# A change to a kernel

A Trainium2 kernel in raw Bass. Each change is traced through the code before it is run; then its result is given, and at the end why.

## The inputs

The reference program's inputs, by name, type and shape:

~~~text
x: int32 [8, 1024]
L0_tok_embed_table: float32 [256, 128]
L0_tok_conv_w: float32 [128, 8, 2]
L0_tok_proj_w: float32 [64, 128]
L0_tok_proj_b: float32 [64]
L0_attn_W_ih_0: float32 [256, 64]
L0_attn_W_hh_0: float32 [256, 256]
L0_attn_b_ih_0: float32 [256]
L0_attn_b_hh_0: float32 [256]
L0_attn_W_ih_1: float32 [256, 256]
L0_attn_W_hh_1: float32 [256, 256]
L0_attn_b_ih_1: float32 [256]
L0_attn_b_hh_1: float32 [256]
L0_attn_fc_w: float32 [64, 256]
L0_attn_fc_b: float32 [64]
L0_ffn_attention_mask: float32 [8, 1, 1, 1024]
L0_ffn_wr: float32 [64, 1]
L0_ffn_br: float32 [1]
L0_ffn_w1: float32 [64, 256]
L0_ffn_b1: float32 [256]
L0_ffn_w2: float32 [256, 64]
L0_ffn_b2: float32 [64]
L1_attn_Wk1: float32 [64, 64]
L1_attn_bk1: float32 [64]
L1_attn_Wk2: float32 [64, 64]
L1_attn_bk2: float32 [64]
L1_attn_Wq1: float32 [64, 64]
L1_attn_bq1: float32 [64]
L1_attn_Wq2: float32 [64, 64]
L1_attn_bq2: float32 [64]
L1_attn_Wv: float32 [64, 64]
L1_attn_bv: float32 [64]
L1_attn_ln_w: float32 [64]
L1_attn_ln_b: float32 [64]
L1_attn_Wo: float32 [64, 64]
L1_attn_bo: float32 [64]
L1_ffn_Wg: float32 [64, 8]
L1_ffn_bg: float32 [8]
L1_ffn_bias: float32 [8]
L1_ffn_W1: float32 [8, 64, 128]
L1_ffn_b1: float32 [8, 128]
L1_ffn_W2: float32 [8, 128, 64]
L1_ffn_b2: float32 [8, 64]
~~~

## The kernel

This version passes the check below. Parts that the changes do not touch are left out, as marked.

~~~python
from contextlib import ExitStack
import numpy as np
import concourse.bass as bass
from concourse import mybir
ALU = mybir.AluOpType
ACT = mybir.ActivationFunctionType
F32 = mybir.dt.float32
F16 = mybir.dt.float16
BF16 = mybir.dt.bfloat16
I32 = mybir.dt.int32
AX = mybir.AxisListType
RMAX = bass.bass_isa.ReduceOp.max
P = 128
KEEP = 511
B, T = 8, 1024
D = 64
H = 256
KH = H // P
TT = T // P
# ... lines 20 to 28 stand in the diff
W_FF1, W_KQ1, W_V, W_G, W_E1, W_WR, W_END = W_AT = 0, 256, 384, 448, 456, 1480, 1481
S_L0, S_L1, S_FC, S_TAB, S_FF1, S_KQ1, S_V, S_G, S_E1, S_WR, S_END = range(11)
OPEN = 1
NORMS = 5
class Chain:
    def __init__(self, eng, sem):
        self.eng, self.sem, self.base, self.n, self.i, self.per = eng, sem, 0, 0, None, 0
    def __call__(self, ins):
        ins.then_inc(self.sem, 1)
        self.n += 1
        at = self.base + self.n
        self.eng.wait_ge(self.sem, at if self.i is None else self.i * self.per + at)
    def loop(self, i, per):
        self.base, self.n, self.i, self.per = self.base + self.n, 0, i, per
    def end(self, count):
        assert self.n == self.per, (self.n, self.per)
        self.base, self.n, self.i = self.base + self.per * count, 0, None
def build(nc, a, out):
    with ExitStack() as ctx:
        def sb(name, shape, dt=F32):
            return ctx.enter_context(nc.sbuf_tensor(name, shape, dt))
# ... lines 50 to 58 stand in the diff
        pick = sb("pick", [P, NT])
        xt = sb("xt", [P, B * T], F16)
        xr = sb("xr", [P, T, B], F16)
        states = sb("states", [P, KH, T, 2, B], F16)
        eye = sb("eye", [P, P])
        eye16 = sb("eye16", [P, P], F16)
        wx = [sb(f"wx{i}", [P, W_END], F16) for i in range(2)]
        whh_hi = [sb(f"whh{l}_hi", [P, KH, H], F16) for l in range(2)]
        whh_lo = [sb(f"whh{l}_lo", [P, KH, H], F16) for l in range(2)]
        wih1_hi = sb("wih1_hi", [P, KH, H], F16)
        wih1_lo = sb("wih1_lo", [P, KH, H], F16)
        wfc_hi = sb("wfc_hi", [P, KH, D], F16)
        wfc_lo = sb("wfc_lo", [P, KH, D], F16)
        wih0_hi = sb("wih0_hi", [P, H], F16)
        wih0_lo = sb("wih0_lo", [P, H], F16)
        bias = sb("bias", [P, 2 * H + 2 * D], BF16)
        B_O, B_V = 2 * H, 2 * H + D
        warm = sb("warm", [P, 1])
        ones = sb("ones", [P, P], BF16)
# ... lines 78 to 88 left out
        xs = sb("xs", [P, TT, 2, D], F16)
        nhalf = sb("nhalf", [P, TT])
        start = sb("start", [1, 64])
        s_w = [sem(f"group{i}_loaded") for i in range(3)]
        s_ids = [sem(f"ids_loaded{i}") for i in range(4)]
        s_out = sem("out_written")
        dve_chain, act_chain, pool_chain = sem("dve_order"), sem("act_order"), sem("pool_order")
        s_mx = sem("largest_weights")
        s_mxa = sem("largest_weights_all")
        s_tab = sem("table_summed")
        s_tabw = sem("table_split")
        s_prep = sem("weights_ready")
        s_pinit = sem("pool_constants")
        s_oh = sem("onehot_ready")
        s_conv = sem("conv_summed")
        s_relu = sem("conv_relu")
        s_proj = sem("proj_summed")
        s_projr = sem("proj_read")
# ... lines 107 to 112 stand in the diff
        s_lo = [sem("state0_low"), sem("state1_low")]
        s_kept = [sem("even_block_kept"), sem("odd_block_kept")]
        s_big = sem("wide_weights_split")
        s_fc = sem("fc_summed")
        s_fcr = sem("fc_read")
        s_fcb = sem("pool_tail")
        s_ff, s_g, s_y, s_yc, s_yt, s_ytr, s_rw = (
            sem(n) for n in ("ff_hidden", "ff_gelu", "ff_summed", "ff_copied", "ff_turned", "ff_kept", "router_summed"))
        s_wr, s_wt, s_wtc, s_wdram, s_wall, s_enough, s_digit = (
            sem(n) for n in ("router_ready", "router_turned", "router_copied", "router_in_dram", "router_spread",
                             "enough_above", "digit_counted"))
        s_thr, s_thr_all, s_above, s_counted = (
            sem(n) for n in ("threshold", "threshold_spread", "above_ready", "above_counted"))
        s_kq, s_kqg, s_ph, s_th, s_thr_r, s_v, s_vr = (
            sem(n) for n in ("kq_hidden", "kq_gelu", "kq_phase", "kq_tanh", "phase_kept", "values_summed", "values_kept"))
        s_phk, s_phi, s_s, s_sm, s_k, s_kt, s_st, s_mem, s_att, s_rt = (
            sem(n) for n in ("key_phasors", "phasors", "scores", "scores_masked", "keys_turned", "keys_copied",
                             "memory_added", "memory_summed", "attention_summed", "attention_kept"))
        s_nt, s_ntc, s_wo, s_wor = (sem(n) for n in ("att_turned", "att_scaled", "att_projected", "att_added"))
        s_gt, s_lg, s_rank, s_lm, s_ex, s_cp, s_ct, s_ctc = (
            sem(n) for n in ("gates_summed", "gates_biased", "gates_compared", "gates_shifted", "gates_exp", "weights_split", "weights_turned",
                             "weights_copied"))
        s_hid, s_r, s_c, s_gp, s_moe, s_moec, s_moet, s_fin = (
            sem(n) for n in ("expert_hidden", "expert_relu", "expert_weight", "expert_weighted", "experts_summed",
                             "experts_copied", "experts_turned", "sequence_done"))
        opened = (*s_hi, *s_lo, s_tr, s_xt, s_xs, s_proj, s_projr, s_relu, s_conv, s_fcr, s_y, s_yt, s_yc,
# ... lines 139 to 142 left out
        ffw2 = sb("ffw2", [P, KH, D])
# ... lines 144 to 149 left out
        sel16 = sb("sel16", [P, NE, P], F16)
# ... lines 151 to 160 left out
        def tmp(name, shape, dt=F32):
            return ph.enter_context(nc.sbuf_tensor(name, shape, dt))
        space = states[:, :, :, :, :].rearrange("p k t s b -> p (k t s b)")
        hi_space, lo_space = space[:, 0:KH * T * B], space[:, KH * T * B:2 * KH * T * B].bitcast(F32)
        big = lo_space[:, 0:W_END]
        rest = lo_space[:, W_END:2 * W_END]
        wrec = lo_space[:, 2 * W_END:2 * W_END + 3 * KH * H].rearrange("p (i k h) -> p i k h", i=3, k=KH)
        wfc = tmp("wfc", [P, KH, D])
        wih0 = tmp("wih0", [P, H])
        brec = tmp("brec", [P, 4, H])
        bsum = tmp("bsum", [P, 2 * H + 2 * D])
        bpart = tmp("bpart", [P, 2 * H + 2 * D], BF16)
        embt = tmp("embt", [P, VOC])
        wconv = tmp("wconv", [P, 2, P])
        tab = [tmp(f"tab{i}", [P, 2, 2, P], F16) for i in range(2)]
        wproj = tmp("wproj", [P, D])
        bproj = tmp("bproj", [P, D])
        vid = tmp("vid", [P, 2])
# ... lines 179 to 186 stand in the diff
            [(wrec[:, :, :, :], a["wrec"]), (wfc[:, :, :], a["wfc"]), (wih0[:, :], a["wih0"]),
             (wproj[:, :], a["wproj"]), (bproj[:, :], a["proj_b"].partition_broadcast(P)),
             (fcb[:, :], a["fc_b"].partition_broadcast(P)), (eye16[:, :], a["eye16"]),
             (brec[:, :, :].rearrange("p a h -> p (a h)"), a["brec"].partition_broadcast(P)),
             (bsum[:, B_O:B_O + 2 * D], a["bov"].partition_broadcast(P))],
            [(big[:, :], a["wx"]), (gate_bias[:, :], a["gb"].partition_broadcast(P)),
             (col[:, :], a["col"]), (ebias[:, :], a["ebias"]), (ffw2[:, :, :], a["ffw2"]), (wkq2[:, :], a["wkq2"]),
# ... lines 194 to 204 left out
        def norm_centre(dve, link, q=0):
            link(dve.reduce_sum(stats[q][:, 0, :], curs[q][:, :, :], AX.X))
            link(dve.tensor_scalar(stats[q][:, 1, :], stats[q][:, 0, :], 1.0 / D, None, ALU.mult))
            dve.tensor_tensor(xc[q][:, :, :], curs[q][:, :, :], spread(stats[q][:, 1, :]),
                              ALU.subtract).then_inc(s_xc, 1)
        def norm_variance(dve, link, k, q=0):
            dve.wait_ge(s_sq, k + 1)
            link(dve.reduce_sum(stats[q][:, 2, :], sq[:, :, :], AX.X))
            dve.tensor_scalar(stats[q][:, 3, :], stats[q][:, 2, :], 1.0 / D, EPS, ALU.mult, ALU.add).then_inc(s_var, 1)
# ... lines 214 to 225 left out
        def norm_low(dve, k):
            dve.wait_ge(s_xh, k + 1)
            dve.tensor_tensor(xs[:, :, 1, :], nrm[:, :, :], xs[:, :, 0, :], ALU.subtract).then_inc(s_xs, 1)
# ... lines 229 to 234 left out
        def norm_turn(pe, dst, k):
            pe.wait_ge(s_xs, OPEN + k + 1)
            pe.wait_ge(s_xt, OPEN + k)
            for t in range(TT):
                mm = pe.transpose(dst.bitcast(F16)[:, t * P:(t + 1) * P],
                                  xs[:, t, :, :].rearrange("p a d -> p (a d)"), eye16[:, :])
            mm.then_inc(s_tr, 1)
# ... lines 242 to 331 stand in the diff
        vv = xr[:, :, :].rearrange("p t b -> p (t b)").bitcast(F32).rearrange("p (n d) -> p n d", d=D)
        gel = tmp("gel", [P, 2, KH, 512])
        yt = tmp("yt", [P, 512])
        th = tmp("th", [P, 2, 512])
        turns = tmp("turns", [P, 512])
        whole = tmp("whole", [P, 512])
# ... lines 338 to 341 left out
        above, equal, before, offs = (lo2[:, 1700 + 64 * i:1764 + 64 * i] for i in range(4))
# ... lines 343 to 347 left out
        gp = tmp("gp", [P, 2, 2, 512])
# ... lines 349 to 352 left out
        lg, gex = tmp("lg", [P, TT, NE]), tmp("gex", [P, TT, NE])
        gdiff = tmp("gdiff", [P, TT, NE, NE])
        grank, gsel, gc, gleft = (tmp(n, [P, TT, NE]) for n in ("grank", "gsel", "gc", "gleft"))
        cp = tmp("cp", [P, TT, P], F16)
        ct = tmp("ct", [P, T], F16)
        gr = gel
        def attention(eng, step, link=None, links=0):
            for n in (-1, 0):
                step(n, n)
            with eng.Fori(0, (B - 4) // 2) as j:
                if link:
                    link.loop(j, links)
                for n in (1, 2):
                    step(n, j * 2 + n)
                if link:
                    link.end((B - 4) // 2)
            for n in range(B - 3, B + 1):
                step(n, n)
        def experts(eng, gate_part, weights, expert, finish, link=None, links=0, before=NE):
# ... lines 372 to 374 left out
            with eng.Fori(0, B - 1) as b:
# ... lines 376 to 390 left out
        def in_pairs_first(eng, step, link=None, links=0):
            with eng.Fori(0, B // 2 - 1) as j:
                if link:
                    link.loop(j, links)
                for n in range(2):
                    step(n, j * 2 + n)
                if link:
                    link.end(B // 2 - 1)
            for n in (B - 2, B - 1):
                step(n, n)
        def in_pairs(eng, step):
            step(0, 0)
            with eng.Fori(0, B // 2 - 1) as j:
                for n in (1, 2):
                    step(n, j * 2 + n)
            step(B - 1, B - 1)
# ... lines 407 to 409 left out
        block = ctx.enter_context(nc.Block())
        @block.sync
        def _(sp):
            for g in range(3):
                for dst, src in loads[g]:
                    sp.dma_start(dst, src).then_inc(s_w[g], 16)
                for i in ((0,), (1, 2, 3), ())[g]:
                    sp.dma_start(ids[:, 2 * i:2 * i + 2, :],
                                 a["x"][2 * i:2 * i + 2, :].partition_broadcast(P)).then_inc(s_ids[i], 16)
            keep_states(sp)
            sp.wait_ge(s_wtc, 1)
            sp.dma_start(router_dram.rearrange("b (t p) -> (b t) p", p=P), wt[0:NT, :]).then_inc(s_wdram, 16)
            sp.wait_ge(s_wdram, 16)
            for b in range(B):
                sp.dma_start(wall[b * 16:b * 16 + 16, :],
                             router_dram[b:b + 1, :].partition_broadcast(16)).then_inc(s_wall, 16)
            for b in range(B):
                sp.wait_ge(s_fin, OPEN + b + 1)
                sp.dma_start(out[b].rearrange("(t p) d -> p t d", p=P),
                             res[:, b * TT:(b + 1) * TT, :]).then_inc(s_out, 16)
            sp.wait_ge(s_out, 16 * B)
        @block.gpsimd
        def _(pool):
            for i, s in enumerate(opened):
# ... lines 434 to 440 stand in the diff
            pool.memset(stat[:, 5, 7:8], 0.0).then_inc(s_pinit, 1)
            pool.memset(ones32[:, :], 1.0).then_inc(s_pinit, 1)
            pool.wait_ge(s_pinit, 8)
            pool.wait_ge(s_mx, 1)
            pool.partition_all_reduce(stat[:, 6, 0:4], stat[:, 5, 0:4], P, RMAX).then_inc(s_mxa, 1)
            link = Chain(pool, pool_chain)
            def split_rows(a, z):
                for part in range(3):
                    link(pool.tensor_copy(bpart[:, a:z], bsum[:, a:z]))
                    link(pool.tensor_copy(bias[32 * part:32 * part + 1, a:z], bpart[32 * part:32 * part + 1, a:z]))
                    if part < 2:
                        link(pool.tensor_tensor(bsum[:, a:z], bsum[:, a:z], bpart[:, a:z], ALU.subtract))
# ... lines 453 to 456 left out
            for l in range(2):
                own = bsum[:, l * H:(l + 1) * H]
                link(pool.tensor_tensor(own, brec[:, 2 * l, :], brec[:, 2 * l + 1, :], ALU.add))
                scaled(own, l)
            split_rows(0, 2 * H)
# ... lines 462 to 464 left out
            def split3(parts, src, left):
                link(pool.tensor_copy(parts[0], src))
                link(pool.tensor_tensor(left, src, parts[0], ALU.subtract))
                link(pool.tensor_copy(parts[1], left))
                link(pool.tensor_tensor(left, left, parts[1], ALU.subtract))
# ... lines 470 to 476 left out
            link(pool.tensor_copy(wx[0][:, :], big[:, :]))
            link(pool.tensor_tensor(wx[1][:, :], big[:, :], wx[0][:, :], ALU.subtract))
            scaled(bsum[:, B_V:B_V + D], S_V)
            split_rows(2 * H, 2 * H + 2 * D)
            split3([eb2p[:, i, :] for i in range(3)], eb2[:, :], rest[:, 0:D])
            link(pool.tensor_copy(sel16[:, :, :], self32[:, :, :]))
# ... lines 483 to 489 stand in the diff
                for q in range(2):
                    norm_rstd(pool, B + j * 2 + q, q)
            with pool.Fori(0, 2 * B) as n:
                norm_rstd(pool, 2 * B + n)
            with pool.Fori(0, B) as b:
                norm_rstd(pool, 4 * B + b)
                pool.wait_ge(s_lg, b + 1)
                pool.tensor_tensor(gdiff[:, :, :, :], lg[:, :, :].unsqueeze(2).to_broadcast([P, TT, NE, NE]),
                                   lg[:, :, :].unsqueeze(3).to_broadcast([P, TT, NE, NE]),
                                   ALU.subtract).then_inc(s_rank, 1)
        @block.scalar
        def _(act):
# ... lines 502 to 506 left out
            act.wait_ge(s_pinit, 8)
            act.wait_ge(s_prep, 1)
            def load_scale(i):
                r = act.alloc_register(f"rescale{i}")
                act.reg_load(r, inv[0:1, i:i + 1].bitcast(I32))
                return r
            rescale = [load_scale(S_L0), load_scale(S_L1)]
# ... lines 514 to 518 left out
            def time_major(b):
                norm_copy(act, xr[:, :, bass.ds(b, 1)].rearrange("p t b -> p (t b)"), bank[3], b)
            table(ACT.Tanh)
            rectify(0)
            with act.Fori(0, B - 1) as b:
                norm_square(act, b)
                rectify(b + 1)
                norm_high(act, b, b)
                time_major(b)
# ... lines 528 to 534 stand in the diff
            table(ACT.Gelu_apprx_tanh)
            def step(s, b):
                if s < B - 1:
                    norm_square(act, B + b + 1, (s + 1) % 2)
                norm_high(act, B + b, B + b)
                norm_copy(act, xt[:, bass.ds(b * T, T)], bank[1], B + b)
            norm_square(act, B, 0)
            in_pairs_first(act, step)
            act.wait_ge(s_wt, 1)
            act.activation(wt[0:NT, :], bank[6][0:NT, P:2 * P], ACT.Copy).then_inc(s_wtc, 1)
            def ff_gelu(q, b, half, first):
                for m in range(KH):
                    act.wait_ge(s_ff, b * 4 + half * 2 + m + 1)
                    if not first:
                        act.wait_ge(s_y, OPEN + b - 1)
                    act.activation((gel, gp)[q][:, half, m, :], bank[2 + m][:, :], ACT.Gelu_apprx_tanh,
                                   bias=column(FF_B1 + m), scale=unscale[S_FF1]).then_inc(s_g, 1)
            def step(s, b):
                if s < B - 1:
                    ff_gelu((s + 1) % 2, b + 1, 0, s == 0)
                act.wait_ge(s_y, OPEN + b + 1)
                if s > 0:
                    act.wait_ge(s_yt, OPEN + b)
                act.activation(yt[:, :], bank[4][:, :], ACT.Identity, bias=column(FF_B2)).then_inc(s_yc, 1)
                if s < B - 1:
                    ff_gelu((s + 1) % 2, b + 1, 1, s == 0)
            for half in range(2):
                ff_gelu(0, 0, half, True)
            in_pairs(act, step)
            table(ACT.Gelu)
            def phase_gelu(b, half):
                act.wait_ge(s_kq, b * 2 + half + 1)
                act.wait_ge(s_ph, OPEN + b * 2 + half)
                act.activation(gel[:, half, 0, :], bank[2][:, :], ACT.Gelu, bias=column(KQ_B1),
                               scale=unscale[S_KQ1]).then_inc(s_kqg, 1)
            def phase_tanh(b, half):
                act.wait_ge(s_ph, OPEN + b * 2 + half + 1)
                act.wait_ge(s_thr_r, OPEN + b * 2)
                act.activation(th[:, half, :], bank[4][:, :], ACT.Tanh, bias=column(KQ_B2)).then_inc(s_th, 1)
            def turn_next(b):
                norm_copy(act, xt[:, bass.ds(b * T, T)], bank[1], 2 * B + b)
            def phases(b, more):
# ... lines 577 to 582 left out
                act.activation(vv[:, span(b), :], tokens(bank[6][:, :]), ACT.Identity,
                               scale=unscale[S_V]).then_inc(s_vr, 1)
# ... lines 585 to 597 left out
            def key_phasors(q, b):
# ... lines 599 to 601 left out
                act.activation(phk[0:D, q, :], rabs[0:D, :], ACT.Sin, bias=col[0:D, QUARTER:QUARTER + 1], scale=-TWO_PI)
                act.activation(phk[D:P, q, :], rph[0:D, bass.ds(b * T, T)], ACT.Sin, scale=TWO_PI).then_inc(s_phk, 1)
            def query_phasors(q, b):
                act.activation(phq[0:D, q, :], rabs[D:P, :], ACT.Sin, bias=col[D:P, QUARTER:QUARTER + 1], scale=-TWO_PI)
                act.activation(phq[D:P, q, :], rph[D:P, bass.ds(b * T, T)], ACT.Sin, scale=TWO_PI).then_inc(s_phi, 1)
            def step(s, b):
                if 1 <= s:
                    norm_square(act, 3 * B + b - 1)
                if s < B - 1:
                    for half in range(2):
                        act.wait_ge(s_k, b * 2 + half + 3)
                        if s >= 0 and half == 0:
                            act.wait_ge(s_st, b + 1)
                        act.activation(kt[:, half * 4:half * 4 + 4, :].rearrange("p t k -> p (t k)"),
                                       bank[half][:, :], ACT.Copy).then_inc(s_kt, 1)
                if s < 0:
                    key_phasors(1, 1)
                    query_phasors(1, 1)
                if 0 <= s < B - 2:
                    act.wait_ge(s_s, b * 2 + 2)
                    key_phasors(s % 2, b + 2)
                if 1 <= s:
                    act.wait_ge(s_nt, b)
                    if s >= 2:
                        act.wait_ge(s_wo, b - 1)
                    act.activation(ntb[:, :], bank[6][:, :], ACT.Identity, bias=column(LN_B),
                                   scale=column(LN_W)).then_inc(s_ntc, 1)
                if 0 <= s < B - 2:
                    act.wait_ge(s_att, b + 1)
                    query_phasors(s % 2, b + 2)
            key_phasors(0, 0)
            query_phasors(0, 0)
            attention(act, step)
            def gate_part(b, e):
                if e == 1:
                    norm_square(act, 4 * B + b)
                elif e == 3:
                    norm_high(act, 4 * B + b, 3 * B + b)
                elif e == 4:
                    norm_copy(act, xt[:, bass.ds(b * T, T)], bank[3], 3 * B + b)
                elif e == 6:
                    act.wait_ge(s_lm, OPEN + b + 1)
                    act.activation(gex[:, :, :], gc[:, :, :], ACT.Exp).then_inc(s_ex, 1)
            def weights(b):
                act.wait_ge(s_ct, OPEN + b + 1)
                act.wait_ge(s_c, OPEN + b * 16)
                act.activation(ct[:, :], bank[3].bitcast(F16)[:, 0:T], ACT.Copy).then_inc(s_ctc, 1)
            def expert(b, e):
                for half in range(2):
# ... lines 651 to 653 left out
                    act.activation(gr[:, e % 2, half, :], bank[4 + half][:, :], ACT.Relu,
                                   bias=ebias[:, e:e + 1], scale=unscale[S_E1]).then_inc(s_r, 1)
# ... lines 656 to 661 left out
        @block.tensor
        def _(pe):
            pe.wait_ge(s_w[0], 16 * len(loads[0]))
            pe.wait_ge(s_tabw, 1)
            for v in range(2):
                for tap in range(2):
                    mm = pe.matmul(bank[0][:, (v * 2 + tap) * P:(v * 2 + tap + 1) * P],
                                   embt[:, v * P:(v + 1) * P], wconv[:, tap, :], start=True, stop=True,
                                   skip_group_check=True)
            mm.then_inc(s_tab, 1)
            def convolve(q, b):
                pe.wait_ge(s_oh, b + 1)
                for half in range(2):
# ... lines 675 to 677 left out
                    for v in range(2):
                        for tap in range(2):
                            for part in range(2):
                                n += 1
                                mm = pe.matmul(bank[half][:, :], tab[part][:, v, tap, :],
# ... lines 683 to 685 left out
            def project0(b):
                pe.wait_ge(s_relu, OPEN + b * 2 + 2)
                pe.wait_ge(s_projr, OPEN + b)
                for t in range(TT):
                    mm = pe.matmul(bank[2][:, t * D:(t + 1) * D], relu[:, t // 4, (t % 4) * P:(t % 4 + 1) * P],
                                   wproj[:, :], start=True, stop=True, skip_group_check=True)
# ... lines 692 to 698 left out
                    project0(j * 2 + q + 1)
                    norm_turn(pe, bank[3], j * 2 + q)
            convolve(1, B - 1)
            project0(B - 1)
            norm_turn(pe, bank[3], B - 2)
            norm_turn(pe, bank[3], B - 1)
# ... lines 705 to 715 stand in the diff
                    pe.wait_ge(s_fcr, OPEN + b - 1)
                for t in range(TT):
                    n = 0
                    for w, part in ((wfc_hi, 0), (wfc_lo, 0), (wfc_hi, 1)):
                        for k in range(KH):
                            n += 1
                            mm = pe.matmul(bank[q * 7][:, t * D:(t + 1) * D],
                                           states[:, k, t * P:(t + 1) * P, part, bass.ds(b, 1)].rearrange(
                                               "p t b -> p (t b)"), w[:, k, :],
                                           start=(n == 1), stop=(n == 6), skip_group_check=True)
                mm.then_inc(s_fc, 1)
            def on_norm(dst, w0, width, b, half):
                for part in range(2):
                    mm = pe.matmul(dst, wx[part][:, w0:w0 + width], xt[:, bass.ds(b * T + half * 512, 512)],
                                   start=(part == 0), stop=(part == 1), skip_group_check=True)
                return mm
            def on_norm_tokens(bnk, w0, width, b, row=None):
                if row is not None:
                    row_bias(bnk, row)
                for t in range(TT):
                    for part in range(2):
                        mm = pe.matmul(bnk[:, t * width:(t + 1) * width], xt[:, bass.ds(b * T + t * P, P)],
                                       wx[part][:, w0:w0 + width], start=(row is None and part == 0),
                                       stop=(part == 1), skip_group_check=True)
                return mm
            def row_bias(bnk, at):
                pe.matmul(bnk[:, :].rearrange("p (t d) -> p t d", d=D), ones[:, :],
                          bias[:, at:at + D].unsqueeze(1).to_broadcast([P, TT, D]), start=True, stop=False,
                          skip_group_check=True)
            def router(b):
                pe.wait_ge(s_xt, OPEN + B + b + 1)
                for t in range(TT):
                    for part in range(2):
                        mm = pe.matmul(bank[6][:, bass.ds(b * TT + t, 1)], xt[:, bass.ds(b * T + t * P, P)],
                                       wx[part][:, W_WR:W_WR + 1], start=(part == 0), stop=(part == 1),
                                       skip_group_check=True)
                mm.then_inc(s_rw, 1)
            def step(s, b):
                if s < B - 2:
                    fc(s % 2, b + 2)
                norm_turn(pe, bank[1], B + b)
                router(b)
            fc(0, 0)
            fc(1, 1)
            in_pairs_first(pe, step)
            pe.wait_ge(s_wr, 1)
            pe.transpose(bank[6][0:NT, P:2 * P], wr[:, :], eye[:, :]).then_inc(s_wt, 1)
            def ff_hidden(b, half):
                for m in range(KH):
# ... lines 765 to 767 left out
            def step(s, b):
                if s < B - 1:
                    ff_hidden(b + 1, 0)
                pe.wait_ge(s_g, OPEN + b * 4 + 4)
                if s > 0:
                    pe.wait_ge(s_yc, OPEN + b)
                for m in range(KH):
                    for half in range(2):
                        mm = pe.matmul(bank[4][half * D:(half + 1) * D, :], ffw2[:, m, :],
                                       (gel, gp)[s % 2][:, half, m, :],
                                       start=(m == 0), stop=(m == KH - 1), skip_group_check=True)
                mm.then_inc(s_y, 1)
                if s < B - 1:
                    ff_hidden(b + 1, 1)
                pe.wait_ge(s_yc, OPEN + b + 1)
                if s > 0:
                    pe.wait_ge(s_ytr, OPEN + b)
                for i in range(4):
                    mm = pe.transpose(bank[5][:, i * P:(i + 1) * P], yt[:, i * P:(i + 1) * P], eye[:, :])
                mm.then_inc(s_yt, 1)
                if s > 0:
                    count_digit(b - 1)
# ... lines 790 to 794 left out
            in_pairs(pe, step)
# ... lines 796 to 799 left out
            pe.matmul(bank[0][:, 64:64 + B], ones32[:, :], sum8, start=True, stop=True, skip_group_check=True)
            pe.matmul(bank[0][:, 128:192], trix[:, :], equal, start=True, stop=True, skip_group_check=True)
            pe.matmul(bank[0][:, 192:256], ones32[:, :], equal, start=True, stop=True,
                      skip_group_check=True).then_inc(s_counted, 1)
# ... lines 804 to 822 left out
            def scores(q, b, first):
                pe.wait_ge(s_phi, b + 1)
                for half in range(2):
                    if not first:
# ... lines 827 to 831 left out
                for half in range(2):
                    if not first:
                        pe.wait_ge(s_sm, b * 2 + half - 1)
                    for i in range(4):
                        t = half * 4 + i
                        mm = pe.matmul(bank[2 + half][:, i * P:(i + 1) * P], phk[:, q, t * P:(t + 1) * P],
                                       phq[:, q, t * P:(t + 1) * P], start=True, stop=True, skip_group_check=True)
                    mm.then_inc(s_s, 1)
            def memory(b, first):
                pe.wait_ge(s_kt, b * 2 + 2)
                if not first:
                    pe.wait_ge(s_mem, b)
                for t in range(TT - 1):
                    mm = pe.matmul(bank[4][:, t * D:(t + 1) * D], kt[:, t, :], values(b, t), start=True, stop=True,
                                   skip_group_check=True)
                mm.then_inc(s_st, 1)
            def read(q, b, first):
                pe.wait_ge(s_sm, b * 2 + 2)
                pe.wait_ge(s_mem, b + 1)
                if not first:
                    pe.wait_ge(s_rt, b)
                for t in range(TT):
                    mm = pe.matmul(bank[5][:, t * D:(t + 1) * D], sm[:, q, t, :], values(b, t),
                                   start=True, stop=(t == 0), skip_group_check=True)
                    if t:
                        mm = pe.matmul(bank[5][:, t * D:(t + 1) * D], phq[:, q, t * P:(t + 1) * P], mem[:, t, :],
                                       start=False, stop=True, skip_group_check=True)
                mm.then_inc(s_att, 1)
            def step(s, b):
                if s < B - 1:
                    scores((s + 1) % 2, b + 1, s < 0)
                if 0 <= s < B:
                    read(s % 2, b, s == 0)
                if s < B - 1:
                    memory(b + 1, s < 0)
                if 1 <= s:
                    pe.wait_ge(s_nrm, 3 * B + b)
                    for i in range(4):
                        mm = pe.transpose(bank[6][:, i * P:(i + 1) * P],
                                          nrm[:, 2 * i:2 * i + 2, :].rearrange("p t d -> p (t d)"), eye[:, :])
                    mm.then_inc(s_nt, 1)
                    pe.wait_ge(s_ntc, b)
                    if s >= 2:
                        pe.wait_ge(s_wor, b - 1)
                    row_bias(bank[7], B_O)
                    for i in range(4):
                        mm = pe.matmul(bank[7][:, i * P:(i + 1) * P], ntb[:, i * P:(i + 1) * P], wobd[:, :],
                                       start=False, stop=True, skip_group_check=True)
                    mm.then_inc(s_wo, 1)
            attention(pe, step)
            pe.wait_ge(s_wor, B)
            def gate_part(b, e):
                if e == 3:
                    norm_turn(pe, bank[3], 3 * B + b)
                elif e == 4:
# ... lines 887 to 889 left out
            def weights(b):
                pe.wait_ge(s_cp, b + 1)
                pe.wait_ge(s_xt, OPEN + 3 * B + b + 1)
                for t in range(TT):
                    mm = pe.transpose(bank[3].bitcast(F16)[:, t * P:(t + 1) * P], cp[:, t, :], eye16[:, :])
# ... lines 895 to 898 left out
            def second(b, e):
                for half in range(2):
                    pe.wait_ge(s_gp, OPEN + b * 16 + e * 2 + half + 1)
                    mm = pe.matmul(bank[2][half * D:(half + 1) * D, :], ew2[:, e, :], gp[:, e % 2, half, :],
                                   start=False, stop=(e == NE - 1), skip_group_check=True)
# ... lines 904 to 911 left out
            def expert(b, e):
                if e == 0:
# ... lines 914 to 917 left out
                    for part in range(3):
                        for half in range(2):
                            pe.matmul(bank[2][half * D:(half + 1) * D, :], eb2p[:, part, :],
                                      ct[:, half * 512:(half + 1) * 512], start=(part == 0), stop=False,
                                      skip_group_check=True)
# ... lines 923 to 938 left out
        @block.vector
        def _(dve):
# ... lines 941 to 943 left out
            dve.wait_ge(s_pinit, 8)
# ... lines 945 to 967 left out
            link(dve.scalar_tensor_tensor(lo, tables, scl[:, S_TAB:S_TAB + 1], hi, ALU.mult, ALU.subtract))
# ... lines 969 to 973 left out
            def norms(q, b, more):
                dve.wait_ge(s_xs, OPEN + b)
                dve.wait_ge(s_proj, OPEN + b + 1)
                dve.scalar_tensor_tensor(cur[:, :, :], tokens(bank[2][:, :]), inv[:, S_TAB:S_TAB + 1],
                                         rows(bproj[:, :]), ALU.mult, ALU.add).then_inc(s_projr, 1)
                dve.wait_ge(s_projr, OPEN + b + 1)
                norm_centre(dve, link)
                dve.tensor_tensor(res[:, bass.ds(b * TT, TT), :], cur[:, :, :], rows(fcb[:, :]), ALU.add)
# ... lines 982 to 991 left out
            for i, (hi, lo, s) in enumerate(((whh_hi[0], whh_lo[0], 0), (wih1_hi, wih1_lo, 1),
                                             (whh_hi[1], whh_lo[1], 1))):
                link(dve.tensor_scalar(hi[:, :, :], wrec[:, i, :, :], scl[:, s:s + 1], None, ALU.mult))
                link(dve.scalar_tensor_tensor(lo[:, :, :], wrec[:, i, :, :], scl[:, s:s + 1], hi[:, :, :],
                                              ALU.mult, ALU.subtract))
            link(dve.tensor_scalar(wih0_hi[:, :], wih0[:, :], scl[:, 0:1], None, ALU.mult))
            link(dve.scalar_tensor_tensor(wih0_lo[:, :], wih0[:, :], scl[:, 0:1], wih0_hi[:, :], ALU.mult, ALU.subtract))
            link(dve.tensor_scalar(wfc_hi[:, :, :], wfc[:, :, :], scl[:, 2:3], None, ALU.mult))
            dve.scalar_tensor_tensor(wfc_lo[:, :, :], wfc[:, :, :], scl[:, 2:3], wfc_hi[:, :, :],
                                     ALU.mult, ALU.subtract).then_inc(s_prep, 1)
# ... lines 1002 to 1017 left out
            def begin(q, b):
                dve.wait_ge(s_xs, OPEN + B + b - 1)
                dve.wait_ge(s_fc, b + 1)
                dve.scalar_tensor_tensor(curs[q][:, :, :], tokens(bank[q * 7][:, :]), inv[:, 2:3], res[:, span(b), :],
                                         ALU.mult, ALU.add).then_inc(s_fcr, 1)
                dve.wait_ge(s_fcr, OPEN + b + 1)
                norm_centre(dve, link, q)
            def step(s, b):
                q = s % 2
                if s < B - 1:
                    begin(1 - q, b + 1)
                norm_scale(dve, B + b, q)
                dve.wait_ge(s_nrm, B + b + 1)
                dve.tensor_tensor(res[:, span(b), :], curs[q][:, :, :], nrm[:, :, :], ALU.add)
                norm_low(dve, B + b)
                if s < B - 1:
                    norm_variance(dve, link, B + b + 1, 1 - q)
# ... lines 1035 to 1039 left out
            dve.tensor_scalar(wr[:, :], bank[6][:, 0:NT], inv[:, S_WR:S_WR + 1], column(WR_B), ALU.mult, ALU.add).then_inc(s_wr, 1)
# ... lines 1041 to 1092 left out
            def phase(b, half):
# ... lines 1094 to 1097 left out
                dve.tensor_tensor(rph[:, bass.ds(b * T + half * 512, 512)], turns[:, :], whole[:, :],
                                  ALU.subtract).then_inc(s_thr_r, 1)
# ... lines 1100 to 1110 left out
            def step(s, b):
                if 0 <= s < B:
                    dve.wait_ge(s_st, b + 1)
                    link(dve.tensor_copy(mem[:, 1, :], bank[4][:, 0:D]))
                    for t in range(2, TT):
                        ins = dve.tensor_tensor(mem[:, t, :], mem[:, t - 1, :], bank[4][:, (t - 1) * D:t * D], ALU.add)
                        if t < TT - 1:
                            link(ins)
                    ins.then_inc(s_mem, 1)
                if 1 <= s:
                    dve.wait_ge(s_att, b)
                    dve.tensor_tensor(cur[:, :, :], tokens(bank[5][:, :]), spread(posr[:, :]), ALU.mult).then_inc(s_rt, 1)
                    dve.wait_ge(s_rt, b)
                    norm_centre(dve, link)
                    norm_variance(dve, link, 3 * B + b - 1)
                if s < B - 1:
                    for half in range(2):
                        dve.wait_ge(s_s, b * 2 + half + 3)
                        dve.tensor_tensor(sm[:, (s + 1) % 2, half * 4:half * 4 + 4, :],
                                          bank[2 + half][:, :].rearrange("p (t k) -> p t k", t=4),
                                          tri[:, :].unsqueeze(1).to_broadcast([P, 4, P]), ALU.mult).then_inc(s_sm, 1)
                if 1 <= s:
                    norm_scale(dve, 3 * B + b - 1)
                    dve.wait_ge(s_wo, b)
                    dve.tensor_tensor(res[:, span(b - 1), :], tokens(bank[7][:, :]), res[:, span(b - 1), :],
                                      ALU.add).then_inc(s_wor, 1)
# ... lines 1137 to 1140 left out
            def gate_part(b, e):
# ... lines 1142 to 1151 left out
                elif e == 5:
                    dve.wait_ge(s_gt, b + 1)
                    dve.scalar_tensor_tensor(lg[:, :, :], bank[0][:, 0:TT * NE].rearrange(
                        "p (t e) -> p t e", t=TT), inv[:, S_G:S_G + 1],
                        gate_bias[:, 0:NE].unsqueeze(1).to_broadcast([P, TT, NE]), ALU.mult, ALU.add).then_inc(s_lg, 1)
                    dve.wait_ge(s_lg, b + 1)
                    link(dve.tensor_reduce(stat[:, 5, :], lg[:, :, :], AX.X, ALU.max))
                    dve.tensor_tensor(gc[:, :, :], lg[:, :, :], per(stat[:, 5, :]), ALU.subtract).then_inc(s_lm, 1)
# ... lines 1160 to 1163 left out
                elif e == 7:
# ... lines 1165 to 1173 left out
                    dve.tensor_tensor(cp[:, :, NE:2 * NE], gleft[:, :, :], cp[:, :, 0:NE],
                                      ALU.subtract).then_inc(s_cp, 1)
# ... lines 1176 to 1182 left out
            def finish(b, more):
                dve.wait_ge(s_moet, OPEN + b + 1)
                own = res[:, span(b), :].rearrange("p (h i) d -> p h i d", h=2)
                dve.tensor_tensor(own, halves(bank[1][:, :]), own, ALU.add).then_inc(s_fin, 1)
# ... lines 1187 to 1212 left out
    for part in range(2):
# ... lines 1214 to 1259 left out
~~~

## The check

Each version is built for the chip and then run in the instruction-level simulator with its race detector on. The run must end, and the outputs must be finite and agree with the reference within bounds. A version can fail by a data race, a semaphore race, a deadlock, NaN or inf, wrong values, a read of memory that it has not written, or a refusal by the build. The simulator fills memory that was never written with NaN and refuses most reads of bytes that still belong to an earlier tile.

## Change 1, to the kernel above

~~~diff
--- before.py
+++ after.py
@@ -20,9 +20,11 @@
 NT = B * TT
 VOC = 256
 NE, HE = 8, 128
-U = 16
-LAG = 10
-OFF = U + LAG
+U = 4
+RING = 32
+KEPT = 16
+LATE = U + 1
+OFF = 2 * U + 1
 EPS = 1e-5
 TWO_PI = 2.0 * np.pi
 MAGIC = 1.5 * 2.0 ** 23
@@ -50,9 +52,8 @@
         def sem(name):
             return ctx.enter_context(nc.semaphore(name))
         bank = [ctx.enter_context(nc.psum_tensor(f"bank{i}", [P, 512], F32)) for i in range(8)]
-        def sums(layer, block, step):
-            own = bank[layer * 4 + block % 2 * 2 + step % 2]
-            return own[:, 0:U * B].rearrange("p (m s b) -> p m s b", m=KH, b=B)
+        def sums(layer, block):
+            return bank[layer * 4 + block % 4][:, 0:KH * U * B].rearrange("p (m s b) -> p m s b", m=KH, b=B)
         res = sb("res", [P, NT, D])
         yw = sb("yw", [P, NT, D])
         wr = sb("wr", [P, NT])
@@ -107,6 +108,7 @@
         s_nrm = sem("normalised")
         s_xc, s_sq, s_var, s_rstd, s_xh, s_xs, s_tr, s_xt = (
             sem(n) for n in ("centred", "squared", "variance", "rstd", "norm_high", "norm_split", "norm_turned", "norm_copied"))
+        s_part = [sem("part0_ready"), sem("part1_ready")]
         s_sum = [sem("sum0_ready"), sem("sum1_ready")]
         s_hi = [sem("state0_high"), sem("state1_high")]
         s_h = [sem("state0_ready"), sem("state1_ready")]
@@ -179,8 +181,7 @@
         ids = hi_space.bitcast(I32).rearrange("p (b t) -> p b t", b=B)
         onehot = tmp("onehot", [P, 2, 2, T + 2], F16)
         relu = tmp("relu", [P, 2, 512])
-        h = [tmp(f"h{l}", [P, 2, KH, U, 2, B], F16) for l in range(2)]
-        h_hi, h_lo = ([h[l][:, :, :, :, i, :] for l in range(2)] for i in range(2))
+        h = [tmp(f"h{l}", [P, KH, RING, 2, B], F16) for l in range(2)]
         h_f = [tmp(f"h{l}_f", [P, 2, KH, B]) for l in range(2)]
         loads = [
             [(embt[:, :], a["embt"]), (wconv[:, :, :], a["wconv"]), (vid[:, :], a["vid"])],
@@ -242,90 +243,116 @@
         def norm_copy(act, dst, src, k):
             act.wait_ge(s_tr, OPEN + k + 1)
             act.activation(dst, src.bitcast(F16)[:, 0:T], ACT.Copy).then_inc(s_xt, 1)
-        def rec_tensor(pe, g, l0, l1):
-            def step(layer, s):
-                u = s % U
-                pq, pu = ((s - 1) // U) % 2, (s - 1) % U
-                own = sums(layer, s // U, s)
-                pe.wait_ge(s_hi[layer], OPEN + s)
-                for w in (whh_hi, whh_lo):
-                    for m in range(KH):
-                        for k in range(KH):
-                            pe.matmul(own[:, m, u // 2, :], w[layer][:, k, m * P:(m + 1) * P],
-                                      h_hi[layer][:, pq, k, pu, :], start=False, stop=False,
-                                      skip_group_check=True)
-                pe.wait_ge(s_lo[layer], OPEN + s)
-                for m in range(KH):
-                    for k in range(KH):
-                        mm = pe.matmul(own[:, m, u // 2, :], whh_hi[layer][:, k, m * P:(m + 1) * P],
-                                       h_lo[layer][:, pq, k, pu, :], start=False, stop=False,
-                                       skip_group_check=True)
-                mm.then_inc(s_sum[layer], 1)
-            if l0:
-                step(0, g)
-            u, block = g % U, g // U
-            if u >= LAG and block + 1 < T // U:
-                for i in range(12 * (u - LAG) // (U - LAG), 12 * (u - LAG + 1) // (U - LAG)):
-                    before0(pe, block + 1, i)
-            if 1 <= block <= T // U and u < LAG:
-                for i in range(28 * u // LAG, 28 * (u + 1) // LAG):
-                    before1(pe, block - 1, i)
-            if l1:
-                step(1, g - OFF)
+        def add(pe, own, w, h, steps):
+            for m in range(KH):
+                for k in range(KH):
+                    mm = pe.matmul(own[:, m, :], w[:, k, m * P:(m + 1) * P], steps(h, k),
+                                   start=False, stop=False, skip_group_check=True)
+            return mm
+        def rec_tensor(pe, g):
+            def low(layer, s):
+                if 0 <= s < T:
+                    pe.wait_ge(s_lo[layer], OPEN + s)
+                    at = (s - 1) % RING
+                    add(pe, sums(layer, s // U)[:, :, s % U, :], whh_hi[layer], h[layer],
+                        lambda h, k: h[:, k, at, 1, :]).then_inc(s_sum[layer], 1)
+                elif s == T and layer == 0:
+                    pe.wait_ge(s_lo[layer], OPEN + T)
+            def high(layer, s):
+                if 0 <= s < T:
+                    pe.wait_ge(s_hi[layer], OPEN + s)
+                    at = (s - 1) % RING
+                    add(pe, sums(layer, s // U)[:, :, s % U, :], whh_hi[layer], h[layer],
+                        lambda h, k: h[:, k, at, 0, :]).then_inc(s_part[layer], 1)
+                elif s == T:
+                    pe.wait_ge(s_hi[layer], OPEN + T)
+            def filled(n, count, piece):
+                if 0 <= n < T // U:
+                    for i in count:
+                        piece(pe, n, i)
+            u, n = g % U, g // U
+            low(0, g - LATE)
+            high(0, g)
+            if u == 0 and 1 <= n <= T // U:
+                rest_of_high(pe, 0, n - 1)
+            elif u == 1:
+                filled(n - 2, range(10, 14), before1)
+            elif u > 1:
+                filled(n + 1, range(3 * u - 6, 3 * u - 3), before0)
+            low(1, g - OFF - LATE)
+            high(1, g - OFF)
+            if u == 0:
+                filled(n - 2, range(8, 10), before1)
+            elif u == 1 and 3 <= n <= T // U + 2:
+                rest_of_high(pe, 1, n - 3)
+            elif u > 1:
+                filled(n - 1, range(4 * u - 8, 4 * u - 4), before1)
+        def rest_of_high(pe, layer, n):
+            own = sums(layer, n)
+            first = (n * U - 1) % RING
+            if first == RING - 1:
+                spans = ((0, 1, first), (1, U, 0))
+            else:
+                spans = ((0, U, first),)
+            for a, z, at in spans:
+                add(pe, own[:, :, a:z, :], whh_lo[layer], h[layer],
+                    lambda h, k: h[:, k, at:at + z - a, 0, :])
         def before0(pe, n, i):
-            odd, m, part = i // 6, i // 3 % 2, i % 3
-            own = sums(0, n, odd)[:, m, :, :]
+            m, part = i // 3, i % 3
+            own = sums(0, n)[:, m, :, :]
             if part == 0:
-                pe.matmul(own, bias[:, m * P:(m + 1) * P], ones[:, 0:U * B // 2], start=(m == 0), stop=False,
+                pe.matmul(own, bias[:, m * P:(m + 1) * P], ones[:, 0:U * B], start=(m == 0), stop=False,
                           skip_group_check=True)
             else:
-                x = xr[:, :, :].rearrange("p (t two) b -> p two t b", two=2)[:, odd, :, :]
                 pe.matmul(own, (wih0_hi, wih0_lo)[part - 1][:, m * P:(m + 1) * P],
-                          x[:, n * U // 2:(n + 1) * U // 2, :],
-                          start=False, stop=False, skip_group_check=True)
+                          xr[:, n * U:(n + 1) * U, :], start=False, stop=False, skip_group_check=True)
         def before1(pe, n, i):
-            odd, m, part = i // 14, i // 7 % 2, i % 7
-            own = sums(1, n, odd)[:, m, :, :]
-            if part == 0:
-                pe.matmul(own, bias[:, H + m * P:H + (m + 1) * P], ones[:, 0:U * B // 2], start=(m == 0), stop=False,
+            at = n * U % RING
+            m = i % 2
+            own = sums(1, n)[:, m, :, :]
+            if i < 2:
+                pe.matmul(own, bias[:, H + m * P:H + (m + 1) * P], ones[:, 0:U * B], start=(m == 0), stop=False,
                           skip_group_check=True)
             else:
-                w, h = ((wih1_hi, h_hi), (wih1_lo, h_hi), (wih1_hi, h_lo))[(part - 1) // 2]
-                k = (part - 1) % 2
-                pe.matmul(own, w[:, k, m * P:(m + 1) * P],
-                          h[0][:, n % 2, k, :, :].rearrange("p (s two) b -> p two s b", two=2)[:, odd, :, :],
+                w, part = ((wih1_hi, 0), (wih1_lo, 0), (wih1_hi, 1))[(i - 2) // 4]
+                k = (i - 2) // 2 % 2
+                pe.matmul(own, w[:, k, m * P:(m + 1) * P], h[0][:, k, at:at + U, part, :],
                           start=False, stop=False, skip_group_check=True)
-        def rec_scalar(act, g, l0, l1, scale):
-            for layer, on, s in ((0, l0, g), (1, l1, g - OFF)):
-                if not on:
-                    continue
-                block, u = s // U, s % U
-                if layer == 1 and u == 0 and block >= 2:
-                    act.wait_ge(s_kept[block % 2], 16 * (block // 2))
-                own = sums(layer, block, s)[:, :, u // 2, :]
-                act.wait_ge(s_sum[layer], s + 1)
-                act.activation(h_hi[layer][:, block % 2, :, u, :], own, ACT.Tanh,
-                               scale=scale[layer]).then_inc(s_hi[layer], 1)
-                act.activation(h_f[layer][:, s % 2, :, :], own, ACT.Tanh,
-                               scale=scale[layer]).then_inc(s_h[layer], 1)
-        def rec_vector(dve, g, l0, l1):
-            for layer, on, s in ((0, l0, g), (1, l1, g - OFF)):
-                if not on:
-                    continue
-                q, u = (s // U) % 2, s % U
-                dve.wait_ge(s_h[layer], s + 1)
-                dve.tensor_tensor(h_lo[layer][:, q, :, u, :], h_f[layer][:, s % 2, :, :],
-                                  h_hi[layer][:, q, :, u, :], ALU.subtract).then_inc(s_lo[layer], 1)
+        def rec_scalar(act, g, scale):
+            for layer in range(2):
+                for part, s in ((1, g - layer * OFF - LATE), (0, g - layer * OFF)):
+                    if not 0 <= s < T:
+                        continue
+                    own = sums(layer, s // U)[:, :, s % U, :]
+                    if part:
+                        act.wait_ge(s_sum[layer], s + 1)
+                        act.activation(h_f[layer][:, s % 2, :, :], own, ACT.Tanh,
+                                       scale=scale[layer]).then_inc(s_h[layer], 1)
+                    else:
+                        if layer == 1 and s % KEPT == 0 and s >= RING:
+                            act.wait_ge(s_kept[s // KEPT % 2], 16 * (s // RING))
+                        act.wait_ge(s_part[layer], s + 1)
+                        act.activation(h[layer][:, :, s % RING, 0, :], own, ACT.Tanh,
+                                       scale=scale[layer]).then_inc(s_hi[layer], 1)
+        def rec_vector(dve, g):
+            for layer in range(2):
+                s = g - layer * OFF - LATE
+                if 0 <= s < T:
+                    dve.wait_ge(s_h[layer], s + 1)
+                    dve.tensor_tensor(h[layer][:, :, s % RING, 1, :], h_f[layer][:, s % 2, :, :],
+                                      h[layer][:, :, s % RING, 0, :], ALU.subtract).then_inc(s_lo[layer], 1)
         def keep_states(sp):
             sp.wait_ge(s_big, 1)
-            for n in range(T // U):
-                sp.wait_ge(s_hi[1], OPEN + (n + 1) * U)
-                sp.wait_ge(s_lo[1], OPEN + (n + 1) * U)
-                sp.dma_start(states[:, :, n * U:(n + 1) * U, :, :].rearrange("p k t s b -> p k (t s b)"),
-                             h[1][:, n % 2, :, :, :, :].rearrange("p k t s b -> p k (t s b)")).then_inc(s_kept[n % 2], 16)
+            for n in range(T // KEPT):
+                sp.wait_ge(s_hi[1], OPEN + (n + 1) * KEPT)
+                sp.wait_ge(s_lo[1], OPEN + (n + 1) * KEPT)
+                at = n % 2 * KEPT
+                sp.dma_start(states[:, :, n * KEPT:(n + 1) * KEPT, :, :].rearrange("p k t s b -> p k (t s b)"),
+                             h[1][:, :, at:at + KEPT, :, :].rearrange("p k t s b -> p k (t s b)")).then_inc(
+                                 s_kept[n % 2], 16)
         def recurrence(eng, slot):
-            for g in range(T + OFF):
-                slot(eng, g, g < T, g >= OFF)
+            for g in range(T + OFF + LATE):
+                slot(eng, g)
         ph.close()
         ph = ctx.enter_context(ExitStack())
         rph = hi_space.bitcast(F32)
@@ -434,7 +461,7 @@
                 pool.memset(start[0:1, i:i + 1], 0.0).then_inc(s, OPEN)
             pool.memset(nhalf[:, :], -0.5).then_inc(s_pinit, 1)
             for l in range(2):
-                pool.memset(h[l][:, 1, :, U - 1, :, :], 0.0).then_inc(s_pinit, 1)
+                pool.memset(h[l][:, :, RING - 1, :, :], 0.0).then_inc(s_pinit, 1)
             pool.memset(ones[:, :], 1.0).then_inc(s_pinit, 1)
             pool.memset(bias[:, :], 0.0).then_inc(s_pinit, 1)
             pool.memset(onehot[:, :, :, 0:1], 0.0).then_inc(s_pinit, 1)
@@ -483,7 +510,7 @@
             link(pool.tensor_tensor(gate_bias[:, 0:NE], gate_bias[:, 0:NE], gate_bias[:, NE:2 * NE], ALU.add))
             pool.tensor_copy(stat[:, 6, 7:8], stat[:, 6, 0:1]).then_inc(s_big, 1)
             for q in range(2):
-                pool.wait_ge(s_kept[q], 16 * (T // U // 2))
+                pool.wait_ge(s_kept[q], 16 * (T // RING))
             pool.wait_ge(s_lo[1], OPEN + T)
             pool.memset(cp[:, :, :], 0.0).then_inc(s_fcb, 1)
             with pool.Fori(0, B // 2) as j:
@@ -528,7 +555,7 @@
             norm_square(act, B - 1)
             norm_high(act, B - 1, B - 1)
             time_major(B - 1)
-            recurrence(act, lambda e, g, l0, l1: rec_scalar(e, g, l0, l1, rescale))
+            recurrence(act, lambda e, g: rec_scalar(e, g, rescale))
             act.wait_ge(s_prep, 4)
             unscale = {i: load_scale(i) for i in (S_FF1, S_KQ1, S_V, S_E1)}
             act.wait_ge(s_w[2], 16 * len(loads[2]))
@@ -705,11 +732,11 @@
             pe.wait_ge(s_pinit, 8)
             pe.wait_ge(s_prep, 3)
             pe.wait_ge(s_xt, OPEN + B)
-            for i in range(12):
+            for i in range(6):
                 before0(pe, 0, i)
             recurrence(pe, rec_tensor)
             for q in range(2):
-                pe.wait_ge(s_kept[q], 16 * (T // U // 2))
+                pe.wait_ge(s_kept[q], 16 * (T // RING))
             pe.wait_ge(s_h[0], T)
             def fc(q, b):
                 if not isinstance(b, int) or b > 1:
~~~

### Trace

1. The hunks in order.
- Constants: U=4, RING=32, KEPT=16, LATE=5, OFF=9; LAG is gone.
- `sums(layer, block)`: one PSUM bank per block, `layer*4 + block%4`, 64 columns as (m 2, s 4, b 8).
- New semaphores `s_part[0..1]`.
- `h[l]` becomes `[P, KH, RING, 2, B]` F16; the `h_hi`/`h_lo` lists go.
- `rec_tensor`, `before0`, `before1`, `rec_scalar`, `rec_vector`, `keep_states`, `recurrence`: all rewritten; `add` and `rest_of_high` are new.
- Pool memset of slot RING-1 in place of buffer 1, step U-1.
- `s_kept` final waits use `16 * (T // RING)` (Pool and PE); the ACT lambda loses two arguments; the prologue runs 6 `before0` pieces.

2. Space and shapes. `h[l]` was 2·2·16·2·8·2 = 2048 bytes a partition; it is now 2·32·2·8·2 = 2048. In `add`, `own[:, m, :]` is [P,8] for one step. In `rest_of_high` it indexes a 4-D view with three indices, giving [P, z-a, 8]. `out[b].rearrange(...)` already indexes fewer dimensions than exist. The moving operand `h[:, k, at:at + z - a, 0, :]` is also [P, z-a, 8] in SBUF. Lambdas are called before `at` changes.

3. PE order in slot g=4n+u: low(0,g-5), high(0,g), a fill, low(1,g-14), high(1,g-9), a fill. ACT in slot g: full tanh of (0,g-5), high tanh of (0,g), then (1,g-14), (1,g-9). Could this cycle? PE waits `OPEN + s` on `s_lo`/`s_hi`, so it needs states from ACT/DVE slot g-1. ACT waits `s_part`/`s_sum >= s + 1`, from PE slot g. DVE waits `s_h` from ACT slot g. Each dependency points to the same or an earlier slot in a fixed engine order, so no cycle arises.

4. Does each step receive every term before its tanh? Layer 0, block 0: the prologue does 6 pieces (bias, wih0_hi, wih0_lo for m=0,1). At g=2 pieces 0..2 of block 1 run, at g=3 pieces 3..5; high(0,4) follows. `rest_of_high(pe, 0, 0)` runs at g=4 after high(0,4) waited `s_hi >= 5`; it needs states -1..2. low(0,0) is at g=5, later on PE, and only it raises `s_sum` to 1. So `h_f` sees bias, x, W_hi·hi, W_lo·hi and W_hi·lo. The high tanh lacks the last two, but `h_lo = h_f - h_hi` carries the difference onward. The product W_lo·lo was also omitted before; the difference is now larger than bare rounding but still a small correction.

5. Layer 1, block N. Pieces 0..3 run at g=4N+6, 4..7 at 4N+7, 8..9 at 4N+8, 10..13 at 4N+9. Decoding i: 0,1 bias; 2..5 wih1_hi on high; 6..9 wih1_lo on high; 10..13 wih1_hi on low, every (m,k) once. High states of block N are covered by high(0,4N+4) at g=4N+4. Low state 4N+3 is covered by low(0,4N+4) at the top of g=4N+9, which waits `s_lo >= OPEN+4N+4`. high(1,4N) comes later in that slot. `rest_of_high(1, N)` runs at g=4N+13 after high(1,4N+4); low(1,4N) runs at 4N+14. The terms are complete.

6. Last trips. g runs to 1037. At g=1024 high(0,T) only waits `s_hi >= 1025`, then `rest_of_high(0,255)`. At g=1029 low(0,T) waits `s_lo >= 1025` and pieces 10..13 of block 255 run. At g=1033 high(1,T) waits and `rest_of_high(1,255)` runs; n=258 satisfies `n <= T // U + 2`. At g=1037 low(1,1023) raises `s_sum[1]` to 1024. Nothing is left uncollected.

7. Ring wrap. For n=0, first=31, so the spans are (0,1,31) and (1,4,0). For n=1, first=3, slots 3..6; n=7, first=27, slots 27..30; n=8 wraps. Slot 31 for step -1 is zeroed in both parts by `h[l][:, :, RING - 1, :, :]` under `s_pinit`, which still counts 8. Is a slot overwritten while read? Writing slot s+32 needs `s_part >= s+33`, raised by a PE matmul long after the last PE reader, `before1` for layer 0 (at most g=s+9) and `low` for layer 1 (g=s+15), and the Trainium skill states that matmuls complete in program order. DVE's read of hi(s) precedes `s_lo`, which PE waited for. `h_f` has two buffers: full tanh s needs low(s), which waited for lo(s-1), so s-2 has been read.

8. Does DVE see hi(s) when only `s_h` is waited? low(s) follows high(s+4) on PE, which waited for hi(s+3), so hi(s) had completed before `s_sum`, the full tanh and `s_h`. Closed.

9. PSUM banks; any unordered access by two engines to the same bank and quadrant is an error. Layer 0 at slot 4n+u:
- The high tanh reads block n, and the next PE write there, high(g+1), waits for it.
- low writes block n-1 or, at u=0, n-2; `rest_of_high` writes block n-1. At u=0 the outstanding full tanh reads block n-2 while `rest_of_high` writes n-1.
- At u=1..3 the full tanh reads n-1, whose next low waits for `s_lo`.
- `before0` fills n+1 at u=2,3; its bank last held n-3, whose full reads ended by step 4n-9, while low has waited for lo(4n-4).

10. Layer 1: at u=0, low is in n-4, high in n-3, fill in n-2. At u=1 the fill of n-2 precedes low; outstanding ACT reads are in n-4 and n-3. `rest_of_high(1, n-3)` then runs with ACT reads only in n-4 and n-2, because high(1,4n-8) waited for hi(4n-9). At u=2,3 low is in n-3, high in n-2, fill in n-1, whose bank held n-5, finished at step 4n-17. No pair meets.

11. Written bits. One block now owns a bank, and `start=(m == 0)` occurs once, on its first piece. The Trainium skill's PSUM page says such a matmul clears the whole 2 KiB bank's bits, after which a matmul without it overwrites clear columns and adds to set ones. So m=1 bias overwrites old data, and later adds accumulate. No second start lands in an open block.

12. Concurrent bytes: `before1` reads strided high parts while DVE writes low parts of the same slots. The access patterns name disjoint bytes. In the passing code PE likewise read the high state while DVE's low write, spanning both k, could be in flight.

13. `keep_states`: 64 DMAs, 32 per semaphore, final 512 = 16·(1024//32). ACT at s=32 waits `s_kept[0] >= 16`, s=48 `s_kept[1] >= 16`, s=64 `s_kept[0] >= 32`. DMA n+2 cannot be issued before ACT passed the wait on DMA n, so one increment stream at a time is in flight per semaphore. DVE's low write follows through `s_sum` and `s_h`. DMA 0 needs lo(1,15), written at g=29; ACT first waits at g=41, so it can be met.

14. Handover: `fc` writes banks 0 and 7. Block 255 of layer 1 is in bank 7; the last DMA waited `s_lo[1] >= 1025`, after that bank's last tanh, and PE waits `s_kept`. Bank 0 is covered by `pe.wait_ge(s_h[0], T)`. Pool's `cp` memset has the same `s_kept` waits, and `pool.wait_ge(s_lo[1], OPEN + T)`.

15. The DVE call of `recurrence` stands in omitted lines; `rec_vector(dve, g)` fits `slot(eng, g)`. No fault was found. The riskiest new access is layer 1's low-part fill at u=1, closed by `pe.wait_ge(s_lo[layer], OPEN + s)` at the top of that slot, with `OPEN + T` for the last block. The remaining doubt is the numerical effect of a high state computed without its low correction. Forecast: the version passes.

Verdict before the run: it passes the check (chance of passing: 88 in 100).

### Result

The version passed the check. It also gave the right result on a Trainium2 chip.

## Why change 1 passed

A near version failed with a data race:

~~~text
RaceCondition: Single-core race (core 0)
WRITE(h0) without proper synchronization with prior op READ(h0) which is PE instruction #24006, but this WRITE is only synchronized with PE instructions through #23994.
Prior Instruction I-37415 :  PE Matmult out=[dt.float32@bank7_set+32:[[512, 128], [1, 32]]] in=[dt.float16@h0_set+456:[[1024, 128], [16, 4], [1, 8]], dt.float16@wih1_hi_set+128:[[512, 128], [1, 128]]] start_tensor_calc=False stop_tensor_calc=False tile_size=(128, 128) tile_position=(0, 0) 
[cut]
~~~

From that version to this one:

~~~diff
--- before.py
+++ after.py
@@ -257,4 +257,6 @@
                     add(pe, sums(layer, s // U)[:, :, s % U, :], whh_hi[layer], h[layer],
                         lambda h, k: h[:, k, at, 1, :]).then_inc(s_sum[layer], 1)
+                elif s == T and layer == 0:
+                    pe.wait_ge(s_lo[layer], OPEN + T)
             def high(layer, s):
                 if 0 <= s < T:
~~~

The easiest place to break is the last block of layer 1's input sums. At g=1029, `filled(n - 2, range(10, 14), before1)` reads the low parts of block 255, steps 1020 to 1023 in ring slots 28 to 31. For earlier blocks the wait arises inside an ordinary `low(0, s)`. Step 1024 does not exist, so only `elif s == T and layer == 0:` with `pe.wait_ge(s_lo[layer], OPEN + T)` makes the tensor queue wait for the last low write.

The near version lacks exactly those two lines. Its message fits: `h0_set+456` is 28·16+8, the low part from slot 28; `[16, 4]` covers four slots; `wih1_hi_set+128` and `bank7_set+32` are m=1, k=0, which is piece 11 of block 255.

Instruction #23994 is likely the last matmul of `low(0, 1023)`: 4 of `low(1, 1014)`, 4 of `high(1, 1019)`, pieces 8 to 11 make 12, reaching #24006. The write, likely the vector engine's low part of step 1023, is ordered only after #23994. The message shows the missing order; the code shows its source. That the read could then take slot 31's older low value is not run.

The trace in hindsight. The forecast was right, and its cause is real: steps 5, 6 and 15 named the low-part fill and the `OPEN + T` wait that the near version lacks.

Step 8 is false at the end: "low(s) follows high(s+4) on PE, which waited for hi(s+3)" fails for s=1021 to 1023, where `high` with s above T does nothing. There `pe.wait_ge(s_hi[layer], OPEN + T)`, met at s=1024, closes it. Step 9 slips at u=3: there high(g+1) writes block n+1, and the next PE write to block n is `rest_of_high`, which follows that `high` and its wait in the same slot, so the order still holds. The other recounted numbers agree.

The run settles step 15's doubt about the high state computed without its low correction, for this check's inputs. Step 15 rested on the left-out `recurrence` call of the vector engine.

To carry over. When a pipelined loop gets its order for one read from a wait inside another step, follow the last block past the final step: a read that still runs there needs the wait even though the step's own work is gone.
